# A change to a kernel

A Trainium2 kernel in Tile. Each change is traced through the code before it is run; then its result is given, and at the end why.

## The inputs

The reference program's inputs, by name, type and shape:

~~~text
x: float32 [8, 8, 256, 256]
L0_conv_fc0_w: float32 [4, 10, 4]
L0_conv_fc0_b: float32 [40]
L0_conv_w_w: float32 [4, 4, 10, 10]
L0_conv_w_b: float32 [4, 40]
L0_conv_sp_w1: float32 [4, 4, 10, 10, 12, 12, 2]
L0_conv_sp_w2: float32 [4, 4, 10, 10, 12, 12, 2]
L0_conv_betas: float32 [4, 4]
L0_conv_fc1_w: float32 [4, 128, 10]
L0_conv_fc1_b: float32 [512]
L0_conv_fc2_w: float32 [4, 2, 128]
L0_conv_fc2_b: float32 [8]
~~~

## The kernel

This version passes the check below. Parts that the changes do not touch are left out, as marked.

~~~python
from contextlib import ExitStack
import numpy as np
import concourse.bass as bass
import concourse.tile as tile
from concourse import mybir
from concourse.masks import make_identity
from concourse._compat import with_exitstack
F32 = mybir.dt.float32
I32 = mybir.dt.int32
AF = mybir.ActivationFunctionType
ALU = mybir.AluOpType
AX = mybir.AxisListType
PSUM = bass.MemoryType.PSUM
NB = 8
C = 8
HW = 256
NPIX = HW * HW
G = 4
WID = 10
NM = 12
HID = 128
EPS = 1e-5
PAD = -2.0
BIG = 3.0e38
NBLK = 3
NCH = 11
NQ = 4
NO = 3
CS = 2 * NCH
PIX = 2 * HW
DR = 2
STEPS = 128
BEHIND = mybir.DependencyInfo(mybir.DependencyClass.Sync, mybir.DependencyReason.DATA)
REST = ("ff", "f", "f", "fC", "fc"), ("f", "fc", "ffC", "ff", "fc")
@with_exitstack
def fno_dilate_kernel(ctx: ExitStack, tc: tile.TileContext, a: dict, out: bass.AP):
    nc = tc.nc
    mm = nc.tensor.matmul
    PE, DVE = mybir.EngineType.PE, mybir.EngineType.DVE
    ACT, SP = mybir.EngineType.Activation, mybir.EngineType.SP
    const = ctx.enter_context(tc.tile_pool(name="const", bufs=1))
    sb = ctx.enter_context(tc.tile_pool(name="sb", bufs=2))
    ps = ctx.enter_context(tc.tile_pool(name="ps", bufs=2, space=PSUM))
    dram = ctx.enter_context(tc.tile_pool(name="dram", bufs=2, space=bass.MemoryType.DRAM))
    def ps_a(name):
        return ps.tile([128, 512], F32, tag="one", bufs=2, name=name)
    def ps_tri(name):
        return ps.tile([128, 3, 512], F32, tag="tri", bufs=2, name=name)
    def ps_four(name):
        one, tri = ps_a(f"{name}_0"), ps_tri(f"{name}_1")
        return one, tri, [one] + [tri[:, i, :] for i in range(3)]
    def part(i):
        return slice(32 * i, 32 * i + 32)
    n_img = a["x"].shape[0]
    turned = const.tile([128, 3, 2048], F32, tag="turned", name="turned")
    def load_x(b):
        for i in range(2):
            nc.sync.dma_start(turned[:, i], a["xw"][b, :, i])
    def load(name, shape, eng=nc.gpsimd):
        t = const.tile(list(shape), F32, tag=f"c_{name}", name=f"c_{name}")
        eng.dma_start(t, a[name])
        return t
    load_x(0)
    beta_p = load("beta_p", (128, 4))
    beta_a = const.tile([128, 4 * G], F32, tag="c_beta_a", name="c_beta_a")
    nc.gpsimd.dma_start(beta_a, a["beta"].partition_broadcast(128))
    ident = const.tile([128, 128], F32, tag="ident", name="ident")
    make_identity(nc, ident)
    grp = load("grp", (128, 128), nc.sync)
    fw = load("fw", (128, 2, 32), nc.sync)
    fw8 = load("fw8", (128, 8, 32), nc.sync)
    stack = load("stack", (128, 32), nc.sync)
    fc0x = load("fc0x", (128, 6))
    fc0c = load("fc0c", (128, 2, 32))
    wbd = load("wbd", (128, 4 * NO, G))
    wt = load("wt", (128, 4, G, 32))
    er = load("er", (128, 2, 32), nc.sync)
    unf = load("unf", (128, 3, 32), nc.sync)
    avg = const.tile([128, 128], F32, tag="avg", name="avg")
    nc.vector.memset(avg, 1.0 / 128)
    xe = load("xe", (128, 6, G, 5), nc.sync)
    wext = const.tile([128, G, WID, 5], F32, tag="c_wext", name="c_wext")
    nc.sync.dma_start(wext.rearrange("p g o j -> p (g o j)"), a["wext"].partition_broadcast(128))
    cz = load("cz", (128, 5, NO, G))
    fold = load("fold", (128, 3, 32))
    rowg = load("rowg", (128, NBLK, NQ, CS))
    binv = load("binv", (128, HW))
    eb = load("eb", (128, NBLK, 32))
    bias3 = load("bias3", (128, 1))
    w1 = load("w1", (128, NBLK, HID))
    w2 = load("w2", (128, G, 47))
    b2 = load("b2", (128, 1))
    edge = load("edge", (128, 4))
    h = const.tile([128, NCH, NQ, PIX], F32, tag="h", name="h")
    yin = const.tile([128, DR + 2, HW + 2], F32, tag="yin", name="yin")
    nc.vector.memset(yin, -BIG)
    y_rows = [dram.tile([C * HW + 2, HW], F32, tag=f"y{i}", bufs=1, name=f"y_rows{i}") for i in range(2)]
    for t in y_rows:
        for r in (0, C * HW + 1):
            nc.gpsimd.dma_start(t[r : r + 1], yin[0:1, 0, :HW])
    zt = const.tile([128, CS, NQ, 32], F32, tag="zt", name="zt")
    nc.vector.memset(zt[:, :, :, NBLK * WID :], 0.0)
    fz = const.tile([128, NO, G, 32], F32, tag="fz", name="fz")
    nc.vector.memset(fz, 0.0)
    fs = const.tile([128, 4, 3, 3, NO, G], F32, tag="fs", name="fs")
    nc.vector.memset(fs, 0.0)
    dc = const.tile([128, 32], F32, tag="dc", name="dc")
    nc.vector.memset(dc, 0.0)
    def softplus(t, n, name):
        e = const.tile([128, n], F32, tag=f"{name}_e", name=f"{name}_e")
        nc.vector.tensor_scalar(e, t, -1.0, None, ALU.mult)
        nc.vector.tensor_tensor(e, e, t, ALU.max)
        nc.scalar.activation(e, e, AF.Exp, scale=-1.0)
        nc.vector.tensor_scalar(e, e, 1.0, None, ALU.add)
        nc.scalar.activation(e, e, AF.Ln)
        sp = const.tile([128, n], F32, tag=f"{name}_sp", name=f"{name}_sp")
        nc.vector.tensor_scalar(sp, t, 0.0, None, ALU.max)
        nc.vector.tensor_tensor(sp, sp, e, ALU.add)
        nc.vector.tensor_scalar(sp, sp, 1e-20, None, ALU.max)
        rs = const.tile([128, n], F32, tag=f"{name}_rs", name=f"{name}_rs")
        nc.vector.tensor_scalar(rs, sp, 1.1, None, ALU.mult)
        nc.vector.reciprocal(rs, rs)
        return sp, rs
    sp_p, rs_p = softplus(beta_p, 4, "bp")
    sp_a, rs_a = softplus(beta_a, 4 * G, "ba")
    io = const.tile([128, 4 * G], F32, tag="io", name="io")
    nc.vector.tensor_copy(io[:, 0:4], sp_a[:, 0:4])
    nc.vector.tensor_tensor(io[:, 4:12], sp_a[:, 4:12], rs_a[:, 0:8], ALU.mult)
    nc.vector.tensor_copy(io[:, 12:16], rs_a[:, 8:12])
    nc.vector.tensor_scalar(w1, w1, sp_p[:, 3:4], None, ALU.mult)
    for g in range(G):
        nc.vector.tensor_scalar(w2[:, g, :], w2[:, g, :], rs_a[:, 12 + g : 13 + g], None, ALU.mult)
    wc = const.tile([128, 32], F32, tag="wc", name="wc")
    p = ps_tri("p_wc")
    for g in range(G):
        mm(p[32 * g : 32 * g + 6, 0, :32], fc0x[part(g), :], wt[part(g), 0, g, :], start=True, stop=True)
    for i in range(2):
        for r in range(4):
            mm(p[part(r), 1, NO * G * i : NO * G * (i + 1)], fc0c[:, i, :], wbd[:, NO * r : NO * (r + 1), :],
               start=True, stop=True)
    nc.vector.memset(wc, 0.0)
    for g in range(G):
        gs = slice(32 * g, 32 * g + 6)
        nc.vector.tensor_scalar(wc[gs, :], p[gs, 0, :32], sp_p[gs, 0:1], None, ALU.mult)
    wm = wbd
    nc.vector.memset(wm, 0.0)
    for g in range(G):
        nc.vector.tensor_scalar(wm[32 * g : 32 * g + 2, :WID, g], wc[32 * g : 32 * g + 2, :WID], -1.0, None, ALU.mult)
    cv = const.tile([128, 2, NO, G], F32, tag="cv", name="cv")
    nc.vector.tensor_tensor(
        cv.rearrange("p i o g -> p (i o) g"), p[:, 1, : 2 * NO * G].rearrange("p (i g) -> p i g", g=G),
        sp_a[:, 0:4].unsqueeze(1).to_broadcast([128, 2 * NO, G]), ALU.mult,
    )
    for l in range(3):
        nc.vector.tensor_tensor(
            cz[:, l], cz[:, l], sp_a[:, 4 * l : 4 * l + 4].unsqueeze(1).to_broadcast([128, NO, G]), ALU.mult,
        )
    nc.vector.tensor_tensor(cz[:, 0], cz[:, 0], cv[:, 0], ALU.add)
    nc.vector.tensor_copy(cz[:, 4], cv[:, 1])
    nc.vector.tensor_tensor(
        wt, wt, io.rearrange("p (l g) -> p l g", l=4).unsqueeze(3).to_broadcast([128, 4, G, 32]), ALU.mult,
    )
    nc.vector.tensor_tensor(
        wext.rearrange("p g o j -> p g (o j)"), wext.rearrange("p g o j -> p g (o j)"),
        io[:, 0:4].unsqueeze(2).to_broadcast([128, G, 5 * WID]), ALU.mult,
    )
    alone = [True]
    def copy_banks(pairs, by_act):
        done = []
        for i, (dst, src) in enumerate(pairs):
            if i in by_act:
                ins = nc.scalar.activation(dst, src, AF.Identity).ins
            else:
                ins = nc.vector.tensor_copy(dst, src).ins
            for other in done:
                if other.engine != ins.engine:
                    tc.declare_no_dep(ins, other, reason="two engines read banks of one tile and write apart")
            done.append(ins)
    def stats_end(st, name, out_):
        mv = sb.tile([128, 2], F32, tag="mv", name=f"mv_{name}")
# ... lines 181 to 183 left out
        p = ps_tri(f"p_st_{name}")[:, 0, :]
        mm(p[:, 0:1], grp, mv[:, 0:1], start=True, stop=True)
        mr = sb.tile([128, 2], F32, tag="mr", bufs=4, name=f"mr_{name}")
        nc.vector.tensor_copy(mr[:, 0:1], p[:, 0:1])
        d = sb.tile([128, 1], F32, tag="d", name=f"d_{name}")
        nc.vector.tensor_tensor(d, mv[:, 0:1], mr[:, 0:1], ALU.subtract)
        nc.vector.scalar_tensor_tensor(mv[:, 1:2], d, d, mv[:, 1:2], ALU.mult, ALU.add)
        yield
        yield
        q = ps_tri(f"p_sv_{name}")[:, 0, :]
        mm(q[:, 0:1], grp, mv[:, 1:2], start=True, stop=True)
        v, r = mv[:, 0:1], mr[:, 1:2]
        nc.vector.tensor_scalar(v, q[:, 0:1], EPS, None, ALU.add)
# ... lines 197 to 199 left out
    def rsqrt(v, r, d):
        nc.vector.tensor_scalar(r.bitcast(I32), v.bitcast(I32), -0.5, float(0x5F3759DF), ALU.mult, ALU.add)
        nc.vector.tensor_scalar(v, v, -0.5, None, ALU.mult)
        for _ in range(4):
            nc.vector.tensor_tensor(d, r, r, ALU.mult)
            nc.vector.tensor_tensor(d, d, v, ALU.mult)
            nc.vector.scalar_tensor_tensor(r, d, 1.5, r, ALU.add, ALU.mult)
    def group_means(p, v):
        mm(p[:, 0:G], avg, v, start=True, stop=True)
        for g in range(G):
            mm(p[part(g), G : G + 1], avg[:, 0:32], v[:, g : g + 1], start=True, stop=True)
    def spectrum_x(b, out_):
        x = turned[:, 0:2].rearrange("p i (g f) -> p i g f", g=G)
        st = sb.tile([128, G, 2, 6], F32, tag="bn", bufs=1, name=f"bn_x{b}")
# ... lines 214 to 217 left out
        mv = sb.tile([128, G, 2], F32, tag="mvx", name=f"mv_x{b}")
# ... lines 219 to 225 left out
        mr = sb.tile([128, 2, G + 1], F32, tag="mrx", name=f"mr_x{b}")
        d = sb.tile([128, 2, G + 1], F32, tag="dx", bufs=1, name=f"d_x{b}")
# ... lines 228 to 270 left out
        cols = a3.rearrange("p g (j k) -> p g j k", j=2)
# ... lines 272 to 285 left out
        bt = sb.tile([128, 2, 3, G, WID], F32, tag="B", bufs=1, name=f"B_{b}_0")
# ... lines 287 to 297 left out
        yield
    def spectrum_table(k, term):
        return 0 if k == term else (1 if k == 0 else 2)
    def windows(g):
        v = zt[:, 0:16, g, : NBLK * WID].rearrange("p r i -> p i r")
        (pp, pn), (i0, i1), (r0, r1) = [tuple(x) for x in v.ap]
        return bass.AP(v.tensor, v.offset, [[pp, pn], [i0, i1], [(CS - 16) * r0, 2], [r0, r1]])
    def spectrum_h(b, l, out_):
        rows = turned.rearrange("p t f -> p (t f)")[:, : NBLK * WID * 128]
        view = rows.rearrange("p (g i k) -> p i g k", g=G, k=32)
        for g in range(G):
            nc.vector.transpose(
                rows[:, 960 * g : 960 * (g + 1)].rearrange("p (i r) -> p i r", r=32), windows(g))
            yield "f" if g % 2 else "fc"
        yield "fc"
        p = ps_a(f"p_b_{b}_{l}")
        for term in range(2):
            for blk in range(NBLK):
                for q in range(4):
                    k0 = 12 * term + 3 * q
                    mm(p[part(q), 120 * term : 120 * term + 120], eb[:, blk, :],
                       view[:, WID * blk : WID * (blk + 1), :, k0 : k0 + 3], start=blk == 0, stop=blk == NBLK - 1)
        half = turned[:, 2, 0:360].rearrange("p (t k g i) -> p t k g i", t=3, k=3, g=G)
        s = io[:, 4 * l : 4 * l + 4].unsqueeze(1).unsqueeze(3).to_broadcast([128, 3, G, WID])
        src = [p[:, 120 * t : 120 * t + 120].rearrange("p (i g k) -> p k g i", i=WID, g=G) for t in range(2)]
        for t in range(2):
            nc.vector.tensor_tensor(half[:, t], src[t], s, ALU.mult)
        nc.vector.tensor_scalar(half[:, 2], half[:, 0], -1.0, None, ALU.mult)
        yield "f"
        for i in range(2):
            for q in range(4):
                mm(p[part(q), 240:480], unf[part(q), i, :],
                   half[part(q), i : i + 2].rearrange("p t k g i -> p (t k g i)"), start=i == 0, stop=i == 1)
        bt = sb.tile([128, 2, 3, G, WID], F32, tag="B", bufs=1, name=f"B_{b}_{l}")
        nc.vector.tensor_copy(bt.rearrange("p t k g i -> p (t k g i)"), p[:, 240:480])
        out_["bt"] = bt
    def load_sw(l, k):
        t = sb.tile([128, G, 2 * WID, WID], F32, tag="sw", bufs=3)
        nc.sync.dma_start(t.rearrange("p g m i -> p (g m i)"), a["spw"][l, k])
        return t
    def mix(b, l, out_):
        s = [sb.tile([128, 3, 2, WID, G], F32, tag=f"S{i}", bufs=1, name=f"S{i}_{b}_{l}") for i in range(2)]
        bt, sw = out_["bt"], out_["sw"]
        for n in range(12):
            k, k2 = n // 4, n // 2 % 2
            pr = turned[:, 2, 1024 * k2 : 1024 * k2 + 800].rearrange("p (g m i) -> p g m i", g=G, i=WID)
            if n % 2 == 0:
                nc.vector.tensor_tensor(
                    pr, sw[k], bt[:, k2, k].unsqueeze(2).to_broadcast([128, G, 2 * WID, WID]), ALU.mult)
            else:
                nc.vector.tensor_reduce(
                    s[k2][:, k].rearrange("p s o g -> p (s o) g"),
                    pr.rearrange("p g m i -> p m g i"), AX.X, ALU.add,
                )
            if l == 0:
                if n % 2 or n > 7:
                    yield
            elif n not in (0, 2, 6, 10):
                yield {1: "fc", 4: "fC", 7: "fC", 9: "fC"}.get(n, "f")
            if n == 2 and l == 3 and b + 1 < n_img:
                load_x(b + 1)
        for i, (x, y, op) in enumerate((
                (s[0][:, :, 0], s[1][:, :, 1], ALU.subtract), (s[0][:, :, 1], s[1][:, :, 0], ALU.add),
                (s[1][:, :, 1], s[0][:, :, 0], ALU.subtract))):
            three = [t[:, :, :9].rearrange("p k (r o) g -> p k r (o g)", r=3) for t in (x, y)]
            nc.vector.tensor_tensor(fs[:, 0:3, i].rearrange("p r k o g -> p k r (o g)"), *three, op)
            nc.vector.tensor_tensor(fs[:, 3, i, :, 0], x[:, :, 9], y[:, :, 9], op)
        yield "fc"
        n_f = 6 * NO * G
        if l > 0:
            nc.vector.tensor_copy(fz[:, :, :, 24], cz[:, l])
        if l < 2:
            nc.vector.tensor_copy(fz[:, :, :, 25], cz[:, 4 if l == 0 else 3])
        one, tri, banks = ps_four(f"p_f_{b}_{l}")
        for term in range(2):
            for r in range(4):
                for q in range(4):
                    mm(banks[q][part(r), :n_f], fold[part(q), term, :],
                       fs[part(q), r, term : term + 2].rearrange("p t k o g -> p (t k o g)"),
                       start=term == 0, stop=term == 1)
        if l == 0:
            mr = out_["mr"]
            nc.vector.tensor_tensor(dc[:, 0:1], mr[:, 0:1], mr[:, 1:2], ALU.mult)
            out_["wcn"] = sb.tile([128, 32], F32, tag="wcn", bufs=1, name=f"wcn_{b}")
            nc.vector.tensor_scalar(out_["wcn"], wc, mr[:, 1:2], None, ALU.mult)
            for r in range(4):
                mm(one[part(r), n_f : n_f + NO * G], dc, wm[:, NO * r : NO * (r + 1), :], start=True, stop=True)
        cols = fz.rearrange("p o g c -> p (o g) c")
        nc.vector.tensor_copy(
            cols[:, :, 6:24].rearrange("p x (q c) -> p q c x", q=3),
            tri[:, :, :n_f].rearrange("p q (c x) -> p q c x", c=6))
        nc.vector.tensor_copy(
            cols[:, :, 0:6].rearrange("p x c -> p c x"), one[:, :n_f].rearrange("p (c x) -> p c x", c=6))
        if l == 0:
            nc.vector.tensor_tensor(
                fz[:, :, :, 24], one[:, n_f : n_f + NO * G].rearrange("p (o g) -> p o g", o=NO), cz[:, 0], ALU.add)
    def rows_of(b, l, side):
        zv = zt[:, :, :, : NBLK * WID].rearrange("p r f (n o) -> p o n r f", n=NBLK)
        if l % 2:
            hold()
        yield "ffc"
        for oi in range(NO):
            name = f"p_g_{b}_{l}_{oi}"
            if oi == 0:
                one, tri, banks = ps_four(name)
            else:
                tri = ps_tri(name)
                banks = [tri[:, r, :] for r in range(3)]
            if l % 2 == 0:
                for r, p in enumerate(banks):
                    mm(p[:, : NBLK * CS * NQ], fz[part(r), oi].rearrange("p g k -> p (g k)"),
                       rowg[part(r)].rearrange("p n j r -> p (n j r)"), start=True, stop=True)
            else:
                for g in range(G):
                    for j in range(NQ):
                        for r, p in enumerate(banks):
                            last = mm(p[part(j), NBLK * CS * g : NBLK * CS * (g + 1)], fz[part(r), oi, g, :],
                               rowg[part(r), :, j, :], start=True, stop=True)
            n = NBLK * CS * NQ
            pairs = []
            for r in (1, 2, 3, 0) if oi == 0 else (0, 1, 2):
                src = banks[r][:, :n]
                if l % 2 == 0:
                    dst = zv[:, NO * r + oi].rearrange("p n r f -> p n f r")
                    src = src.rearrange("p (n f r) -> p n f r", n=NBLK, r=CS)
                else:
                    dst = zv[:, NO * r + oi].rearrange("p n r f -> p f n r")
                    src = src.rearrange("p (f n r) -> p f n r", f=NQ, n=NBLK)
                pairs.append((dst, src))
            by_act = (1, 3) if alone[0] or l % 2 and oi == 0 else ()
            copy_banks(pairs, by_act if oi < 2 else (0, 2))
            yield "fcf"[oi]
            if l == 3 and oi != 1:
                next(side, None)
        if l % 2:
            hold(last)
        if l < 3:
            yield "t"
    def read_x(b, c):
        if b < n_img:
            for g in range(G):
                nc.sync.dma_start(h[32 * g : 32 * g + 6, c].rearrange("p f w -> p (f w)"), a["xp"][b, c, g])
    def layer(b, l, out_, stored, side, ahead):
        group_in_f = l % 2 == 1
        def turn(c, halves=(0, 1)):
            dst = turned[:, c % 3].rearrange("p (s f x) -> p f s x", s=2, f=NQ)
            for i in halves:
                nc.vector.transpose(
                    dst[:, 2 * i : 2 * i + 2], h[:, c, 2 * i : 2 * i + 2].rearrange("p f (s x) -> p f s x", s=2))
        def chunks_of(k):
            return sorted(range(2 * k, min(2 * k + 2, NCH)), key=lambda c: c % 3)
        def transform(k):
            cs = chunks_of(k)
            n, lo = len(cs), cs[0] % 3
            step = cs[-1] % 3 - lo if n == 2 else 1
            t = turned[:, lo : lo + step * (n - 1) + 1 : step].rearrange("p n (r v i) -> p n r v i", r=2 * NQ, v=8)
            one, tri, banks = ps_four(f"p_d_{b}_{l}_{k}")
            for v in range(8):
                for q in range(NQ):
                    mm(banks[q][part(v % 4), : 240 * n], fw8[part(q), v, :],
                       t[part(q), :, :, v, : NBLK * WID], start=v < 4, stop=v >= 4)
            e = turned[:, (2 * k + 1) % 3, : 960 * n].rearrange("p (q x) -> p q x", q=NQ)
            nc.vector.tensor_copy(e[:, 0], one[:, : 240 * n])
            nc.scalar.activation(e[:, 1:4], tri[:, :, : 240 * n], AF.Identity)
        def gather(k):
            cs = chunks_of(k)
            n = len(cs)
            e = turned[:, (2 * k + 1) % 3, : 960 * n].rearrange("p (q r f i) -> p q r f i", q=NQ, r=2 * n, f=NQ)
            p = ps_a(f"p_u_{b}_{l}_{k}")
            for g in range(NQ):
                m = e[:, :, :, g].rearrange("p q r i -> p r q i") if group_in_f else e[:, g]
                mm(p[part(g), : 240 * n], stack, m, start=True, stop=True)
            src = p[:, : 240 * n].rearrange("p (r g i) -> p r g i", r=2 * n, g=G)
            if cs == sorted(cs):
                nc.vector.tensor_copy(zt[:, 4 * k : 4 * k + 2 * n, :, : NBLK * WID], src)
            else:
                for i, c in enumerate(cs):
                    nc.vector.tensor_copy(zt[:, 2 * c : 2 * c + 2, :, : NBLK * WID], src[:, 2 * i : 2 * i + 2])
        def burst(c):
            one, tri, banks = ps_four(f"p_z_{b}_{l}_{c}")
            for f in range(NQ):
                for q in range(NQ):
                    o = banks[q][part(f), :]
                    if l == 0:
                        k = slice(32 * q, 32 * q + 6)
                        mm(o, wcn[k, :], h[k, c, f, :], start=True, stop=False)
                    else:
# ... lines 485 to 517 left out
        for k in range((NCH + 1) // 2):
# ... lines 519 to 532 left out
            if k == 0:
# ... lines 534 to 537 left out
                yield "cf"
                continue
            if k == 1:
                turn(1)
# ... lines 542 to 548 left out
                turn(3, (1,))
                continue
            yield "ft" if pair else "f"
            turn(c)
            transform(k - 1)
            yield "t"
            if pair:
                burst(c + 1)
                yield "t"
                turn(c + 1, (0,))
            yield "fc"
            if pair:
                turn(c + 1, (1,))
# ... lines 562 to 566 left out
    def start(b, out_):
        if b < n_img:
            if b == 0:
                out_["sw"] = [load_sw(0, k) for k in range(3)]
            yield from spectrum_x(b, out_)
            yield from mix(b, 0, out_)
    def rest(b, then):
        c = 0 if b == 0 else NCH - 4
        for n, _ in enumerate(then):
            yield REST[b > 0][n]
            for _ in range(2 if b == 0 else 1):
                if c < NCH:
                    read_x(b + 1, c)
                    c += 1
        for i in range(c, NCH):
            read_x(b + 1, i)
    def layers(b, stored, d, then, ahead):
        for l in range(4):
            if l > 0:
                yield from spectrum_h(b, l, d)
                yield from mix(b, l, d)
            yield from rows_of(b, l, then)
            yield from layer(b, l, d, stored, then, ahead)
        yield "stored"
        yield from rest(b, then)
    spare = h.rearrange("p c f w -> p (c f w)")
    ya = spare[:, : 18 * (HW + 2)].rearrange("p (r w) -> p r w", r=18)
    ma = spare[:, 6144 : 6144 + 18 * HW].rearrange("p (r w) -> p r w", r=18)
    oa = spare[:, 12288 : 12288 + 16 * HW].rearrange("p (r w) -> p r w", r=16)
    def across(r0, r1):
        m = ma[:, r0:r1]
        nc.vector.tensor_tensor(m, ya[:, r0:r1, 0:HW], ya[:, r0:r1, 1 : HW + 1], ALU.max)
        nc.vector.tensor_tensor(m, m, ya[:, r0:r1, 2 : HW + 2], ALU.max)
    def down(r0, r1):
        o = oa[:, r0:r1]
        nc.vector.tensor_tensor(o, ma[:, r0:r1], ma[:, r0 + 1 : r1 + 1], ALU.max)
        nc.vector.tensor_tensor(o, o, ma[:, r0 + 2 : r1 + 2], ALU.max)
    def dilate_early(t):
        across(1 + 2 * t, 3 + 2 * t)
        if t == 0:
            nc.gpsimd.dma_start(ya[0:127, 17, 1 : HW + 1], ya[1:128, 1, 1 : HW + 1])
        else:
            down(2 * t - 1, 2 * t + 1)
        if t == 3:
            nc.vector.tensor_scalar(ya[:, 17, :], ya[:, 17, :], edge[:, 1:2], None, ALU.min)
            across(17, 18)
        if t == 7:
            nc.gpsimd.dma_start(ya[1:128, 0, 1 : HW + 1], ya[0:127, 16, 1 : HW + 1])
            down(15, 16)
    def dilate_last(b, stats):
        d = {}
        yield from stats_end(stats, f"y{b}", d)
        mr = d["mr"]
        nc.vector.tensor_scalar(ya[:, 0, :], ya[:, 0, :], edge[:, 0:1], None, ALU.min)
        across(0, 1)
        down(0, 1)
        nc.vector.tensor_scalar(oa, oa, mr[:, 0:1], mr[:, 1:2], ALU.subtract, ALU.mult)
        for w in (0, HW - 1):
            nc.vector.tensor_scalar(oa[:, :, w : w + 1], oa[:, :, w : w + 1], PAD, None, ALU.max)
        for i, r in enumerate((0, 15)):
            nc.vector.tensor_scalar(oa[:, r, :], oa[:, r, :], edge[:, 2 + i : 3 + i], None, ALU.max)
        o_rows = out[b].rearrange("c (p r w) -> (c p) r w", p=16, r=16)
        for i in range(4):
            r = slice(4 * i, 4 * i + 4)
            nc.vector.tensor_tensor(oa[:, r], oa[:, r], ya[:, 4 * i + 1 : 4 * i + 5, 1 : HW + 1], ALU.add)
            (nc.sync, nc.gpsimd)[i % 2].dma_start(o_rows[:, r], oa[:, r])
        yield
    held = [None]
    def now_or_later(f):
        if held[0] is None:
            f()
        else:
            held[0].append(f)
    def hold(after=None):
        due, held[0] = held[0], [] if after is None else None
        for f in due or ():
            tc.add_manual_dep(f().ins, after.ins.name, BEHIND, reason="load behind the rows")
    sums_due = []
    def sum_up():
        while sums_due:
            sums_due.pop(0)()
    def head(b, stored, stats):
        hs, acts, box, done = {}, {}, {}, [0, 0]
        last = b + 1 == n_img
# ... lines 651 to 653 left out
        def load_state(k):
            if k < NQ * NCH:
                j, c = k // NCH, k % NCH
                hs[k] = sb.tile([128, PIX], F32, tag="hs", bufs=4, name=f"hs_{b}_{k}")
                now_or_later(lambda: nc.sync.dma_start(hs[k], stored[c][:, PIX * j : PIX * (j + 1)]))
        def load_y(t):
            if t < 8:
                if last:
                    y = ya[:, 1 + 2 * t : 3 + 2 * t, 1 : HW + 1]
                else:
                    y = sb.tile([128, 512], F32, tag="yp", name=f"y_{b}_{t}")
                    y = y.rearrange("p (s w) -> p s w", s=2)
                box[t] = y
                now_or_later(lambda: nc.sync.dma_start(
                    y, a["x"][b].rearrange("c (p t s w) -> (c p) t s w", p=16, t=8, s=2)[:, t]))
        def first():
# ... lines 670 to 674 left out
            act = sb.tile([128, G, 512], F32, tag="act", bufs=4, name=f"act_{b}_{n}")
# ... lines 676 to 709 left out
        def ahead(n):
            load_state(n)
            if n == 1:
                load_y(0)
        return done, first, second, ahead
    def dilate(b, stats):
# ... lines 716 to 720 left out
        for r in range(0, 16, DR):
# ... lines 722 to 730 left out
            m = sb.tile([128, DR + 2, HW], F32, tag="m", bufs=1, name=f"m_{b}_{r}")
# ... lines 732 to 735 left out
            o = sb.tile([128, DR, HW], F32, tag="o", bufs=1, name=f"o_{b}_{r}")
# ... lines 737 to 750 left out
        for i, (b, (done, first, second, _)) in enumerate(heads):
# ... lines 752 to 762 left out
    def tail():
        if tails and next(tails[0], tails) is tails:
            tails.pop(0)
    stats_of = {}
    with tc.manual_schedule(engines={PE, DVE, ACT, SP}):
        d = {}
        for _ in start(0, d):
            pass
        for b in range(n_img):
            stored = [dram.tile([128, NQ * PIX], F32, tag=f"hs{c}", name=f"stored_{b}_{c}") for c in range(NCH)]
            nxt, new, n_ready = {}, None, 0
            for n in layers(b, stored, d, start(b + 1, nxt), nxt):
                if n == "ready":
                    if new is None:
                        if b + 1 < n_img:
                            stats_of[b] = sb.tile([128, 8, 6], F32, tag="bn_y", name=f"bn_y{b}")
# ... lines 779 to 793 left out
        while heads:
            for kind in "ffc":
                if heads:
                    step(kind)
# ... lines 798 to 801 left out
def _angle(n):
    return 2.0 * np.pi * (np.asarray(n, np.int64) % HW) / HW
def _row_of():
    rows = np.full((NBLK, NQ, NCH, 2), -1)
    for n in range(HW // 2):
        j, c, blk = n // 32, n % 32 // 3, n % 32 % 3
        rows[blk, j, c] = 16 * (n % 16) + 2 * (n // 16) + np.arange(2)
    return rows
def _tables():
    f32 = np.float32
    w, ky = np.arange(HW), np.arange(NM)
    kx = np.concatenate([np.arange(NM), np.arange(HW - NM, HW)])
    row_of = _row_of()
    real = row_of >= 0
    fw = np.zeros((HW, 32))
    fw[:, :NM] = np.cos(_angle(np.outer(w, ky)))
    fw[:, NM : 2 * NM] = -np.sin(_angle(np.outer(w, ky)))
    fw8 = np.tile(fw.reshape(8, 32, 32).transpose(1, 0, 2), (4, 1, 1))
    fw = fw.reshape(2, 128, 32).transpose(1, 0, 2)
    half = np.arange(NM + 1)
    er = np.zeros((HW, 32))
    er[:, : NM + 1] = np.cos(_angle(np.outer(w, half)))
    er[:, NM + 1 : 2 * NM + 1] = np.sin(_angle(np.outer(w, half[1:])))
    er = er.reshape(2, 128, 32).transpose(1, 0, 2)
    unf = np.zeros((4, 32, 3, 32))
    for i in range(2 * NM):
        m, sign = (i, 1.0) if i < NM else (2 * NM - i, -1.0)
        unf[:, m, 0, i] = 1.0
        if m:
            unf[:, NM + m, 1, i], unf[:, NM + m, 2, i] = sign, -sign
    full = np.zeros((HW, 32))
    full[:, : NM + 1] = np.cos(_angle(np.outer(w, half)))
    full[:, NM + 1 : 2 * NM + 1] = np.sin(_angle(np.outer(w, half[1:])))
    eh = np.where(real[..., None], full[row_of], 0.0).reshape(NBLK, NQ, CS, 32).transpose(1, 2, 0, 3)
    eb = np.zeros((NQ, 32, NBLK, 32))
    eb[:, :16], eb[:, 48 - CS :] = eh[:, :16], eh[:, 16:]
    line = np.linspace(0.0, 1.0, HW).astype(f32)
    rowg = np.zeros((4, 32) + row_of.shape)
    n = np.arange(NM + 1)
    ang = _angle(n[:, None, None, None, None] * row_of)
    rowg[:, : NM + 1] = np.where(real, np.cos(ang), 0.0)
    rowg[:, NM + 1 : 2 * NM + 1] = np.where(real, np.sin(ang), 0.0)[1:]
    rowg[:, 2 * NM + 1] = np.where(real, line[row_of], 0.0)
    fold = np.zeros((4, 32, 3, 32))
    for i in range(2 * NM):
        m, sign = (i, 1.0) if i < NM else (2 * NM - i, -1.0)
        fold[:, i, 0, m] = 1.0
        if m:
            fold[:, i, 1, NM + m], fold[:, i, 2, NM + m] = -sign, sign
    binv = np.zeros((4, 32, HW))
    c = np.where(ky == 0, 1.0, 2.0)[:, None] / NPIX
    at = 6 * (ky // 3) + ky % 3
    binv[:, at] = c * np.cos(_angle(np.outer(ky, w)))
    binv[:, at + 3] = -c * np.sin(_angle(np.outer(ky, w)))
    binv[:, 2 * NM] = 1.0
    binv[:, 2 * NM + 1] = line
    planes = [np.broadcast_to(line[:, None], (HW, HW)), np.broadcast_to(line, (HW, HW)), np.ones((HW, HW))]
    xe = np.zeros((4, 32, 2, 3, G, 5))
    for j, v in enumerate(planes):
        f = np.fft.fft2(v.astype(np.float64))[kx][:, :NM].reshape(2 * NM, 4, 3).transpose(1, 0, 2)
        xe[:, : 2 * NM, 0, :, :, 2 + j] = f.real[..., None]
        xe[:, : 2 * NM, 1, :, :, 2 + j] = f.imag[..., None]
    p = np.arange(128)
    grp = (p[:, None] // 32 == p // 32) / 32.0
    edge = np.zeros((128, 4))
    top, bottom = p % 16 == 0, p % 16 == 15
    edge[:, 0], edge[:, 1] = np.where(top, -BIG, BIG), np.where(bottom, -BIG, BIG)
    edge[:, 2], edge[:, 3] = np.where(top, PAD, -BIG), np.where(bottom, PAD, -BIG)
    tables = {
        "fw": fw, "fw8": fw8, "stack": np.tile(np.eye(32), (4, 1)), "er": er, "unf": unf.reshape(128, 3, 32),
        "eb": eb.reshape(128, NBLK, 32),
        "rowg": rowg.reshape(128, NBLK, NQ, CS),
        "fold": fold.reshape(128, 3, 32), "binv": binv.reshape(128, HW),
        "xe": xe.reshape(128, 6, G, 5), "grp": grp, "edge": edge,
    }
    return {k: np.ascontiguousarray(v, f32) for k, v in tables.items()}
def _layout(x, fc0_w, fc0_b, w_w, w_b, sp_w1, sp_w2, betas, fc1_w, fc1_b, fc2_w, fc2_b):
    z = lambda *s: np.zeros(s, np.float32)
    fc0x, fc0c, wbd, wt = z(128, 6), z(128, 2, 32), z(128, 4 * NO, G), z(128, 4, G, 32)
    bias3, beta_p, cz = z(128, 1), z(128, 4), z(4, 32, 5, NO, G)
    w1, w2, b2 = z(128, NBLK, HID), z(HID, G, 47), z(128, 1)
    for o in range(WID):
        cz[o // NO, 0, :3, o % NO] = w_b[:3].reshape(3, G, WID)[:, :, o]
    for g in range(G):
        beta_p[32 * g : 32 * g + 32] = betas[:, g]
        bias3[32 * g + 30] = 1.0
        w1[32 * g + 30] = fc1_b[HID * g : HID * (g + 1)]
        s = slice(32 * g, 32 * g + WID)
        fc0c[s, 0, 0], fc0c[s, 0, 25] = fc0_b[WID * g : WID * (g + 1)], fc0_w[g, :, 2]
        fc0c[s, 1, 0] = fc0_w[g, :, 3]
        wbd[s, :WID, g] = w_w[0, g].T
        for blk in range(NBLK):
            o = slice(WID * blk, WID * (blk + 1))
            s = slice(32 * g + WID * blk, 32 * g + WID * (blk + 1))
            fc0x[s, 2 * blk : 2 * blk + 2] = fc0_w[g, :, 0:2]
            bias3[s, 0] = w_b[3, WID * g : WID * (g + 1)]
            w1[s, blk] = fc1_w[g].T
            for q in range(NQ):
                wt[32 * q + WID * blk : 32 * q + WID * (blk + 1), :, g, o] = w_w[:, g].transpose(2, 0, 1)
        w2[:, g, 15], w2[:, g, 31] = fc2_w[g, 0], fc2_w[g, 1]
    b2[:, 0] = np.repeat(fc2_b, 16)
    spw = z(4, 3, 4, 32, G, 2, WID, WID)
    for n, w in enumerate((sp_w1, sp_w2)):
        v = w.reshape(4, G, WID, WID, NM, 4, 3, 2).transpose(0, 6, 5, 4, 1, 7, 3, 2)
        spw[:, :, :, NM * n : NM * (n + 1)] = v
    rows = np.where(_row_of() < 0, 0, _row_of()).transpose(2, 0, 1, 3)
    xp = x.reshape(-1, G, 2, HW, HW)[:, :, :, rows]
    xp = xp.transpose(0, 3, 1, 4, 2, 5, 6, 7)
    return {
        "x": np.ascontiguousarray(x).reshape(x.shape[0], C, NPIX),
        "xw": np.ascontiguousarray(x.reshape(-1, C, 2, 128, HW).transpose(0, 3, 2, 1, 4)).reshape(-1, 128, 2, C * HW),
        "xp": np.ascontiguousarray(xp).reshape(x.shape[0], NCH, G, 6, NQ * PIX),
        "fc0x": fc0x, "fc0c": fc0c, "wbd": wbd, "cz": cz.reshape(128, 5, NO, G), "wt": wt, "bias3": bias3,
        "beta_p": beta_p, "w1": w1, "w2": w2, "b2": b2,
        "beta": np.ascontiguousarray(betas).reshape(1, 16),
        "wext": np.concatenate([fc0_w, fc0_b.reshape(G, WID, 1)], 2).reshape(1, 200),
        "spw": spw.reshape(4, 3, 128, -1),
    }
def kernel(**inputs):
    import concourse.bacc as bacc
    from concourse.bass_utils import run_bass_kernel_spmd as run
    given = {k.replace("L0_conv_", ""): np.asarray(v) for k, v in inputs.items()}
    arrays = {f"in_{k}": np.ascontiguousarray(v) for k, v in {**_tables(), **_layout(**given)}.items()}
    n_img = given["x"].shape[0]
    nc = bacc.Bacc("TRN2", target_bir_lowering=False, num_devices=1)
    aps = {
        k[3:]: nc.dram_tensor(k, v.shape, mybir.dt.from_np(v.dtype), kind="ExternalInput").ap()
        for k, v in arrays.items()
    }
    out = nc.dram_tensor("out", (n_img, C, NPIX), F32, kind="ExternalOutput").ap()
    with tile.TileContext(nc) as tc:
        fno_dilate_kernel(tc, aps, out)
    r = run(nc, [arrays], core_ids=[0])
    return r.results[0]["out"].reshape(n_img, C, HW, HW)
~~~

## The check

Each version is built for the chip and then run in the instruction-level simulator with its race detector on. The run must end, and the outputs must be finite and agree with the reference within bounds. A version can fail by a data race, a semaphore race, a deadlock, NaN or inf, wrong values, a read of memory that it has not written, or a refusal by the build. The simulator fills memory that was never written with NaN and refuses most reads of bytes that still belong to an earlier tile. Tile gives a tile its slot at its first write; tiles of one tag take their slots in the order in which the code first writes them, while other ready work may be reordered; a deadlock over slots is found when the kernel is built.

## Change 1, to the kernel above

~~~diff
--- before.py
+++ after.py
@@ -81,9 +81,10 @@
     xe = load("xe", (128, 6, G, 5), nc.sync)
     wext = const.tile([128, G, WID, 5], F32, tag="c_wext", name="c_wext")
     nc.sync.dma_start(wext.rearrange("p g o j -> p (g o j)"), a["wext"].partition_broadcast(128))
-    cz = load("cz", (128, 5, NO, G))
-    fold = load("fold", (128, 3, 32))
-    rowg = load("rowg", (128, NBLK, NQ, CS))
+    cz = load("cz", (128, 48))
+    cz, cz1 = cz[:, : 3 * NO * G].rearrange("p (l o g) -> p l o g", l=3, o=NO), cz[:, 3 * NO * G : 3 * NO * G + WID]
+    fold = load("fold", (128, 2, 32))
+    rowg = load("rowg", (128, NQ, 2, NBLK * CS))
     binv = load("binv", (128, HW))
     eb = load("eb", (128, NBLK, 32))
     bias3 = load("bias3", (128, 1))
@@ -104,6 +105,9 @@
     nc.vector.memset(fz, 0.0)
     fs = const.tile([128, 4, 3, 3, NO, G], F32, tag="fs", name="fs")
     nc.vector.memset(fs, 0.0)
+    fz2 = fz.rearrange("p o g c -> p (o g) c")[:, :WID]
+    fs2 = fs.rearrange("p r i k o g -> p (r i k o g)")[:, : 4 * 9 * WID]
+    fs2 = fs2.rearrange("p (g i k o) -> p g i k o", g=G, i=3, k=3)
     dc = const.tile([128, 32], F32, tag="dc", name="dc")
     nc.vector.memset(dc, 0.0)
     def softplus(t, n, name):
@@ -151,12 +155,13 @@
         cv.rearrange("p i o g -> p (i o) g"), p[:, 1, : 2 * NO * G].rearrange("p (i g) -> p i g", g=G),
         sp_a[:, 0:4].unsqueeze(1).to_broadcast([128, 2 * NO, G]), ALU.mult,
     )
-    for l in range(3):
+    for i, l in enumerate((0, 2)):
         nc.vector.tensor_tensor(
-            cz[:, l], cz[:, l], sp_a[:, 4 * l : 4 * l + 4].unsqueeze(1).to_broadcast([128, NO, G]), ALU.mult,
+            cz[:, i], cz[:, i], sp_a[:, 4 * l : 4 * l + 4].unsqueeze(1).to_broadcast([128, NO, G]), ALU.mult,
         )
     nc.vector.tensor_tensor(cz[:, 0], cz[:, 0], cv[:, 0], ALU.add)
-    nc.vector.tensor_copy(cz[:, 4], cv[:, 1])
+    nc.vector.tensor_copy(cz[:, 2], cv[:, 1])
+    nc.vector.tensor_scalar(cz1, cz1, sp_p[:, 1:2], None, ALU.mult)
     nc.vector.tensor_tensor(
         wt, wt, io.rearrange("p (l g) -> p l g", l=4).unsqueeze(3).to_broadcast([128, 4, G, 32]), ALU.mult,
     )
@@ -359,21 +364,34 @@
         for i, (x, y, op) in enumerate((
                 (s[0][:, :, 0], s[1][:, :, 1], ALU.subtract), (s[0][:, :, 1], s[1][:, :, 0], ALU.add),
                 (s[1][:, :, 1], s[0][:, :, 0], ALU.subtract))):
+            if l % 2:
+                nc.vector.tensor_tensor(fs2[:, :, i].rearrange("p g k o -> p k o g"), x, y, op)
+                continue
             three = [t[:, :, :9].rearrange("p k (r o) g -> p k r (o g)", r=3) for t in (x, y)]
             nc.vector.tensor_tensor(fs[:, 0:3, i].rearrange("p r k o g -> p k r (o g)"), *three, op)
             nc.vector.tensor_tensor(fs[:, 3, i, :, 0], x[:, :, 9], y[:, :, 9], op)
         yield "fc"
-        n_f = 6 * NO * G
-        if l > 0:
-            nc.vector.tensor_copy(fz[:, :, :, 24], cz[:, l])
-        if l < 2:
-            nc.vector.tensor_copy(fz[:, :, :, 25], cz[:, 4 if l == 0 else 3])
+        if l % 2:
+            src, cols = fs2.rearrange("p g i k o -> p g i (k o)"), fz2
+            nc.vector.memset(fz2[:, :, 25], 0.0)
+            if l == 1:
+                nc.vector.tensor_copy(fz2[:, :, 24], cz1)
+            else:
+                nc.vector.memset(fz2[:, :, 24], 0.0)
+        else:
+            src, cols = fs.rearrange("p r i k o g -> p r i (k o g)"), fz.rearrange("p o g c -> p (o g) c")
+            if l == 2:
+                nc.vector.tensor_copy(fz[:, :, :, 24], cz[:, 1])
+                nc.vector.memset(fz[:, :, :, 25], 0.0)
+            else:
+                nc.vector.tensor_copy(fz[:, :, :, 25], cz[:, 2])
+        n_f = 6 * cols.shape[1]
         one, tri, banks = ps_four(f"p_f_{b}_{l}")
         for term in range(2):
             for r in range(4):
                 for q in range(4):
                     mm(banks[q][part(r), :n_f], fold[part(q), term, :],
-                       fs[part(q), r, term : term + 2].rearrange("p t k o g -> p (t k o g)"),
+                       src[part(q), r, term : term + 2].rearrange("p t x -> p (t x)"),
                        start=term == 0, stop=term == 1)
         if l == 0:
             mr = out_["mr"]
@@ -382,7 +400,6 @@
             nc.vector.tensor_scalar(out_["wcn"], wc, mr[:, 1:2], None, ALU.mult)
             for r in range(4):
                 mm(one[part(r), n_f : n_f + NO * G], dc, wm[:, NO * r : NO * (r + 1), :], start=True, stop=True)
-        cols = fz.rearrange("p o g c -> p (o g) c")
         nc.vector.tensor_copy(
             cols[:, :, 6:24].rearrange("p x (q c) -> p q c x", q=3),
             tri[:, :, :n_f].rearrange("p q (c x) -> p q c x", c=6))
@@ -391,10 +408,9 @@
         if l == 0:
             nc.vector.tensor_tensor(
                 fz[:, :, :, 24], one[:, n_f : n_f + NO * G].rearrange("p (o g) -> p o g", o=NO), cz[:, 0], ALU.add)
-    def rows_of(b, l, side):
-        zv = zt[:, :, :, : NBLK * WID].rearrange("p r f (n o) -> p o n r f", n=NBLK)
-        if l % 2:
-            hold()
+    def rows_even(b, l):
+        zv = zt[:, :, :, : NBLK * WID].rearrange("p r f (n o) -> p o n f r", n=NBLK)
+        n = NBLK * CS * NQ
         yield "ffc"
         for oi in range(NO):
             name = f"p_g_{b}_{l}_{oi}"
@@ -403,34 +419,43 @@
             else:
                 tri = ps_tri(name)
                 banks = [tri[:, r, :] for r in range(3)]
-            if l % 2 == 0:
-                for r, p in enumerate(banks):
-                    mm(p[:, : NBLK * CS * NQ], fz[part(r), oi].rearrange("p g k -> p (g k)"),
-                       rowg[part(r)].rearrange("p n j r -> p (n j r)"), start=True, stop=True)
-            else:
-                for g in range(G):
+            for r, p in enumerate(banks):
+                mm(p[:, :n], fz[part(r), oi].rearrange("p g k -> p (g k)"),
+                   rowg[part(r), :, r % 2, :], start=True, stop=True)
+            pairs = [(zv[:, NO * r + oi], banks[r][:, :n].rearrange("p (f n r) -> p n f r", n=NBLK, r=CS))
+                     for r in ((1, 2, 3, 0) if oi == 0 else (0, 1, 2))]
+            copy_banks(pairs, (0, 2) if oi == 2 else (1, 3) if alone[0] else ())
+            yield "fcf"[oi]
+        if l < 3:
+            yield "t"
+    def rows_odd(b, l, side):
+        zv = zt[:, :, :, : NBLK * WID].rearrange("p r g (n o) -> p g o n r", n=NBLK)
+        hold()
+        yield "ffc"
+        for part_of, by_act, kinds in ((((0, 1, 2), (3, 4, 5)), (2, 3), "fc"), (((9,), (6, 7, 8)), (1, 4, 5), "f")):
+            one, tri, banks = ps_four(f"p_g_{b}_{l}_{part_of[0][0]}")
+            pairs = []
+            for i, os in enumerate(part_of):
+                for at, o in enumerate(os):
                     for j in range(NQ):
-                        for r, p in enumerate(banks):
-                            last = mm(p[part(j), NBLK * CS * g : NBLK * CS * (g + 1)], fz[part(r), oi, g, :],
-                               rowg[part(r), :, j, :], start=True, stop=True)
-            n = NBLK * CS * NQ
-            pairs = []
-            for r in (1, 2, 3, 0) if oi == 0 else (0, 1, 2):
-                src = banks[r][:, :n]
-                if l % 2 == 0:
-                    dst = zv[:, NO * r + oi].rearrange("p n r f -> p n f r")
-                    src = src.rearrange("p (n f r) -> p n f r", n=NBLK, r=CS)
-                else:
-                    dst = zv[:, NO * r + oi].rearrange("p n r f -> p f n r")
-                    src = src.rearrange("p (f n r) -> p f n r", f=NQ, n=NBLK)
-                pairs.append((dst, src))
-            by_act = (1, 3) if alone[0] or l % 2 and oi == 0 else ()
-            copy_banks(pairs, by_act if oi < 2 else (0, 2))
-            yield "fcf"[oi]
-            if l == 3 and oi != 1:
+                        for k in range(2):
+                            two = slice(64 * k, 64 * k + 64)
+                            last = mm(banks[2 * i + k][part(j), 2 * NBLK * CS * at : 2 * NBLK * CS * (at + 1)],
+                                      fz2[two, o, :], rowg[two, j].rearrange("p g x -> p (g x)"),
+                                      start=True, stop=True)
+                for k in range(2):
+                    src = banks[2 * i + k][:, : 2 * NBLK * CS * len(os)]
+                    src = src.rearrange("p (o g n r) -> p g o n r", g=2, n=NBLK, r=CS)
+                    dst = zv[:, 2 * k : 2 * k + 2, os[0] : os[-1] + 1]
+                    if len(os) == 1:
+                        pairs.append((dst[:, :, 0], src[:, :, 0]))
+                    else:
+                        pairs += [(dst[:, g], src[:, g]) for g in range(2)]
+            copy_banks(pairs, by_act)
+            yield kinds
+            if l == 3:
                 next(side, None)
-        if l % 2:
-            hold(last)
+        hold(last)
         if l < 3:
             yield "t"
     def read_x(b, c):
@@ -585,7 +610,7 @@
             if l > 0:
                 yield from spectrum_h(b, l, d)
                 yield from mix(b, l, d)
-            yield from rows_of(b, l, then)
+            yield from rows_odd(b, l, then) if l % 2 else rows_even(b, l)
             yield from layer(b, l, d, stored, then, ahead)
         yield "stored"
         yield from rest(b, then)
@@ -836,12 +861,17 @@
     eb = np.zeros((NQ, 32, NBLK, 32))
     eb[:, :16], eb[:, 48 - CS :] = eh[:, :16], eh[:, 16:]
     line = np.linspace(0.0, 1.0, HW).astype(f32)
+    row_of = row_of.transpose(1, 0, 2, 3)
+    real = row_of >= 0
     rowg = np.zeros((4, 32) + row_of.shape)
     n = np.arange(NM + 1)
     ang = _angle(n[:, None, None, None, None] * row_of)
     rowg[:, : NM + 1] = np.where(real, np.cos(ang), 0.0)
     rowg[:, NM + 1 : 2 * NM + 1] = np.where(real, np.sin(ang), 0.0)[1:]
     rowg[:, 2 * NM + 1] = np.where(real, line[row_of], 0.0)
+    two = np.zeros((4, 32, NQ, 2, NBLK * CS))
+    for g in range(G):
+        two[g, :, :, g % 2] = rowg[g].reshape(32, NQ, NBLK * CS)
     fold = np.zeros((4, 32, 3, 32))
     for i in range(2 * NM):
         m, sign = (i, 1.0) if i < NM else (2 * NM - i, -1.0)
@@ -870,18 +900,20 @@
     tables = {
         "fw": fw, "fw8": fw8, "stack": np.tile(np.eye(32), (4, 1)), "er": er, "unf": unf.reshape(128, 3, 32),
         "eb": eb.reshape(128, NBLK, 32),
-        "rowg": rowg.reshape(128, NBLK, NQ, CS),
-        "fold": fold.reshape(128, 3, 32), "binv": binv.reshape(128, HW),
+        "rowg": two.reshape(128, NQ, 2, NBLK * CS),
+        "fold": fold[:, :, :2].reshape(128, 2, 32), "binv": binv.reshape(128, HW),
         "xe": xe.reshape(128, 6, G, 5), "grp": grp, "edge": edge,
     }
     return {k: np.ascontiguousarray(v, f32) for k, v in tables.items()}
 def _layout(x, fc0_w, fc0_b, w_w, w_b, sp_w1, sp_w2, betas, fc1_w, fc1_b, fc2_w, fc2_b):
     z = lambda *s: np.zeros(s, np.float32)
     fc0x, fc0c, wbd, wt = z(128, 6), z(128, 2, 32), z(128, 4 * NO, G), z(128, 4, G, 32)
-    bias3, beta_p, cz = z(128, 1), z(128, 4), z(4, 32, 5, NO, G)
+    bias3, beta_p, cz = z(128, 1), z(128, 4), z(4, 32, 3, NO, G)
     w1, w2, b2 = z(128, NBLK, HID), z(HID, G, 47), z(128, 1)
+    cz1 = z(128, NO * G)
+    cz1[::32, :WID] = w_b[1].reshape(G, WID)
     for o in range(WID):
-        cz[o // NO, 0, :3, o % NO] = w_b[:3].reshape(3, G, WID)[:, :, o]
+        cz[o // NO, 0, :2, o % NO] = w_b[0:3:2].reshape(2, G, WID)[:, :, o]
     for g in range(G):
         beta_p[32 * g : 32 * g + 32] = betas[:, g]
         bias3[32 * g + 30] = 1.0
@@ -911,7 +943,7 @@
         "x": np.ascontiguousarray(x).reshape(x.shape[0], C, NPIX),
         "xw": np.ascontiguousarray(x.reshape(-1, C, 2, 128, HW).transpose(0, 3, 2, 1, 4)).reshape(-1, 128, 2, C * HW),
         "xp": np.ascontiguousarray(xp).reshape(x.shape[0], NCH, G, 6, NQ * PIX),
-        "fc0x": fc0x, "fc0c": fc0c, "wbd": wbd, "cz": cz.reshape(128, 5, NO, G), "wt": wt, "bias3": bias3,
+        "fc0x": fc0x, "fc0c": fc0c, "wbd": wbd, "cz": np.concatenate([cz.reshape(128, -1), cz1], 1), "wt": wt, "bias3": bias3,
         "beta_p": beta_p, "w1": w1, "w2": w2, "b2": b2,
         "beta": np.ascontiguousarray(betas).reshape(1, 16),
         "wext": np.concatenate([fc0_w, fc0_b.reshape(G, WID, 1)], 2).reshape(1, 200),
~~~

### Trace

1. Hunks in order.
- Loads: `cz` becomes (128,48), viewed as (3,NO,G) plus `cz1` (10 columns); `fold` (128,2,32); `rowg` (128,4,2,66).
- New views `fz2` of `fz` and `fs2` of `fs`.
- Prologue scales `cz[:,0:2]`, copies `cv[:,1]` to `cz[:,2]`, scales `cz1`.
- `mix`: odd layers write `fs2`, `fz2`; `n_f` becomes 72 or 60; tags "one", "tri".
- `rows_even` and `rows_odd` replace `rows_of`; PSUM banks, `zt`.
- Host tables and layout: `two`, `fold[:, :, :2]`, `cz`, `cz1`.

2. Shapes. Host `cz` is 36 + 12 = 48 columns; `cz1` takes 36:46. `rowg` grows from 264 to 528 floats, +1056 B per partition; `fold` shrinks 128 B, `cz` 48 B. Net about +0.9 KiB. The total cannot be formed because lines are left out; `h` alone is 88 KiB, `turned` 24 KiB, `act` 32 KiB, `zt` 11 KiB. A refusal for space is possible but not shown. `fold` is read only with `term` in `range(2)`, so dropping slice 2 loses nothing.

3. Biases. Host `w_b[0:3:2]` gives layers 0 and 2 in `cz[:,0]`, `cz[:,1]`, scaled by `sp_a` for l = 0, 2. Layer 2 copies `cz[:,1]` to column 24; layer 0 copies `cz[:,2]` (the old `cz[:,4]`) to column 25. `cz1[::32,:WID] = w_b[1]` puts group g at partition 32g. It is scaled by `sp_p[:,1:2]`, the softplus of `betas[1,g]` on partitions 32g..32g+31, the same factor the old code took from `sp_a[:,4+g]`. Layer 3 had `cz[:,3]` = 0; the new memset of `fz2[:,:,24]` gives the same.

4. Column 25. Old: written at l=0, zeroed at l=1 through `cz[:,3]`. New: odd layers zero `fz2[:,:,25]` (entries 0..9), l=2 zeroes all 12 entries, l=0 rewrites all 12. Column 24 is rewritten at l=0 (the add), l=1, l=2, l=3 for every entry read. Columns 0:24 are rewritten for `cols.shape[1]` entries. Columns 26:32 keep the prologue memset. Each layer therefore reads only what it wrote or a zero.

5. Does `fs2` pollute what even layers read? `fs` per partition has r blocks of 108 floats: index r*108 + i*36 + k*12 + o*4 + g. `fs2` covers flat 0..359. Even layers rewrite r = 0..2 (0..323) in full. For r = 3 they write only `fs[:, 3, i, :, 0]`, i.e. o = 0. Flat 324..359 is r=3, i=0: its o = 1, 2 positions (328..335, 340..347, 352..359) were zero and now keep odd-layer data at l=2 and at l=0 of later images. The data are finite sums of `s`.

6. Following that data. The fold matmul with r=3, term 0 reads `src[part(q),3,0:2]`, including the stale columns. A matmul keeps moving columns separate, so stale (o=1,2) columns land in output columns with x = (o g) in 4..11 on partitions 96..127. They are copied into `fz[96:128, 1:3, :, 0:24]`. In `rows_even`, `fz[part(3), oi]` is read only at `oi == 0`; for oi = 1, 2 `banks` has three entries, r = 0..2. The stale values end in entries never read. At l=0 the `dc`/`wm` matmul is unchanged. This suspicion closes on `banks = [tri[:, r, :] for r in range(3)]`.

7. Odd `mix` layout. `x = s[0][:,:,0]` is (p,k,o,g) = (3,10,4); `fs2[:,:,i]` rearranged "p k o g" is (3,10,4), three free dims. `src[part(q), r, term:term+2]` is group r, 2×30 = 60 contiguous columns, ordered (t,k,o), so c = 3t+k, x = o. Output lands on `part(r)` = group r. `n_f` = 60; the copies use `c=6`, x = 10, matching `fz2` (10 entries). Columns 6q+c are as before.

8. Fold accumulation. Row tile q writes bank q only. In each bank, quadrant r gets start at term 0 and accumulation at term 1. The Trainium skill, PSUM — Partial Sum Buffer, states that groups in different quadrants of one bank are independent, so the sums hold at width 60 as at 72.

9. `rows_even` operand. `two[g,:,:,g%2] = rowg[g]`, and all four `rowg[g]` are equal. `rowg[part(r), :, r % 2, :]` reads the non-zero slot: shape (32,4,66), 264 columns ordered (j, n, r). After the transpose `row_of` is (NQ,NBLK,NCH,2), so this order is right. The source "p (f n r) -> p n f r" matches `zv[:, o]` = (n,f,r). `eh` is computed before the transpose and `_layout` calls `_row_of()` afresh, so both are untouched. o = 3r+oi is at most 9 (r=3, oi=0).

10. `rows_odd` matmuls. lhsT `fz2[two,o,:]` is (64,32), starting at partition 0 or 64; rhs `rowg[two,j]` is (64,132) on the same partitions. For k=0, group 0 rows carry the table in slot 0 and zeros in slot 1, group 1 the reverse. Output columns 0:66 are group 2k, 66:132 group 2k+1. Output goes to `part(j)`, 32 partitions, as in the old odd branch. Widths: at = 2 ends at 396 ≤ 512. The K=64 row tile with a 32-column tile is new; the Trainium skill, TensorE: Matmul & The Clock Gate, asks for tile positions at 0/32/64/96 matching the operands, which these meet.

11. Bank conflict between row tiles? Row tile k writes `banks[2i+k]`: k=0 banks 0, 2; k=1 banks 1, 3. No bank gets both row tiles within one `ps_four`. Every matmul has start and stop; a later start clears bits only, earlier columns keep their data.

12. Coverage of `zt`. Round 1: o 0..2 and 3..5; round 2: o 9 and 6..8; each for g 0..3. All ten o are written. Source "p (o g n r)" matches column 132·at + 66g + 22n + r; destination `zv` is (g,o,n,r). Each copy has three free dims; the single-o case (2,3,22) also.

13. Readers on two engines. Round 1 pairs: 0,1 bank 0 (`one`); 2,3 bank 1; 4,5 bank 2; 6,7 bank 3. `by_act` (2,3) gives ScalarE all of bank 1, VectorE the rest. Round 2: pair 0 bank 0, pair 1 bank 1, pairs 2,3 bank 2, pairs 4,5 bank 3. `by_act` (1,4,5) gives ScalarE banks 1 and 3, VectorE banks 0 and 2. No bank is read by both engines, so `declare_no_dep` removes no needed order. Destinations differ in g or o, so the bytes are disjoint. In `rows_even` the choice equals the old one for even l.

14. Schedule. Yields in odd layers change from "ffc","f","c","f" to "ffc","fc","f": the same letters in the same order. `next(side)` still runs twice at l=3. Round 2 takes an extra "one" slot; each round's tiles are written and copied before the yield, and "one" has bufs=2. `hold(last)` now releases after the second round, with the same two f steps between `hold()` and release as before ("ffc", then f, c, f). `step`, `first` and `head` are partly left out, so slot use there is not traced.

15. Weighing. No certain fault appears. The stale `fs` region is the riskiest new access and is closed by the three-bank list for oi > 0. The cross-engine PSUM reads are closed by the `by_act` tuples. Residual risks, in order met: a build refusal for about 0.9 KiB more SBUF or the 64×32 tile, then a slot deadlock from the extra "one" tile. The version is expected to pass.

Verdict before the run: it passes the check (chance of passing: 77 in 100).

### Result

The version passed the check. It also gave the right result on a Trainium2 chip.

## Why change 1 passed

A near version failed with a data race:

~~~text
PsumBankConflict: PSUM bank conflict (core 0): Activation READ(p_g_0_1_0_1_1153) and the earlier DVE READ(p_g_0_1_0_1_1153) both use PSUM bank 3, partitions 0-31, and nothing orders them: the earlier instruction is DVE instruction #194 and engine Activation is only synchronized with DVE instructions through #191.
Prior Instruction I-1204 : DVE TensorCopy wait:S[PE_49]>=692 out=[dt.float32@zt_133_set+64:[[2816, 128], [1, 3], [10, 3], [128, 22]]] in=[dt.float32@p_g_0_1_0_1_1153_set:[[1536, 128], [132, 3], [1, 66]]] 
[cut]
~~~

From that version to this one:

~~~diff
--- before.py
+++ after.py
@@ -433,5 +433,5 @@
         hold()
         yield "ffc"
-        for part_of, by_act, kinds in ((((0, 1, 2), (3, 4, 5)), (3, 5, 7), "fc"), (((9,), (6, 7, 8)), (1, 2, 4), "f")):
+        for part_of, by_act, kinds in ((((0, 1, 2), (3, 4, 5)), (2, 3), "fc"), (((9,), (6, 7, 8)), (1, 4, 5), "f")):
             one, tri, banks = ps_four(f"p_g_{b}_{l}_{part_of[0][0]}")
             pairs = []
~~~

The weak place is `copy_banks` as called from `rows_odd`. It calls `declare_no_dep` for every two copies on different engines. In the passing kernel's `rows_of` each bank gave one copy, so any `by_act` was safe. Now `pairs += [(dst[:, g], src[:, g]) for g in range(2)]` gives two copies per bank, and both must run on one engine.

The rule comes from the Trainium skill, PSUM — Partial Sum Buffer: a ScalarE read and a VectorE read of one bank and quadrant collide, even on disjoint columns. The message agrees.

The tuples keep this rule. In round 1, pairs 2 and 3 are `banks[1]`, and `(2, 3)` gives both to ScalarE. In round 2, `(1, 4, 5)` gives ScalarE all of `banks[1]` and `banks[3]`.

The near version's `(3, 5, 7)` splits all three `tri` banks between the engines. I-1204 reads the start of `p_g_0_1_0_1_1153` with `[132, 3], [1, 66]` and writes `zt` at +64, which is group 2: this is pair 2, on VectorE. The ScalarE instruction is cut from the message and is likely pair 3. By the code, `(1, 2, 4)` splits `banks[2]` and `banks[3]` too; the message does not reach them.

The trace in hindsight. Step 13 decided it: it mapped each pair to its bank and checked both tuples, the very line on which the near version failed. Steps 5 and 6 correctly closed the stale `fs` floats 328..335, 340..347 and 352..359.

Step 14 miscounts: "the same two f steps between `hold()` and release". The yields "ffc", "fc", "f" hold four f letters; the old code also has four, so the conclusion stands.

Steps 2 and 14 rested on left-out lines. The build settles the 880 B of extra SBUF and the extra "one" tile. The right result on the chip supports the 64-row, 32-column matmul tiles of step 10.

To carry over. When a change alters how many copies leave each PSUM bank, and the copies are split between ScalarE and VectorE with their dependency declared away, list each copy's index with its bank and confirm that no bank has readers on both engines.
